# A change to a kernel

A Trainium2 kernel in raw Bass. Each change is traced through the code before it is run; then its result is given, and at the end why.

## The inputs

From the reference program:

~~~python
kernel_name = 'mk_adj_ffn_d1_adj_r2_1a37ab'
_drawn_inputs = setup_inputs
def setup_inputs(seed: int=0):
    np.random.seed(seed)
    _w = jnp.asarray
    def _rec_inputs():
        import jax
        import jax.numpy as jnp
        _gk = jax.random.key(seed)
        x = -0.0002422 + 1 * jax.random.normal(jax.random.fold_in(_gk, 1), (128, 128, 128), jnp.float32)
        _a = jax.random.bernoulli(jax.random.fold_in(_gk, 2), 0.125, (128, 128, 128))
        _a = jnp.logical_or(_a, jnp.swapaxes(_a, -1, -2))
        _a = jnp.logical_or(_a, jnp.eye(128, dtype=bool))
        adj = _a.astype(jnp.int32)
        return (x, adj)
    x, adj = _rec_inputs()
    def _L0_gnn_setup():
        import jax, jax.numpy as jnp
        import numpy as np
        NEG_INF = -9000000000000000.0
        LEAKY_SLOPE = 0.2
        key = jax.random.key(seed)
        k1, k2, k3, k4, k5, k6 = jax.random.split(key, 6)
        B, N, D = (256, 200, 128)
        hidden = jax.random.normal(k1, (B, N, D), dtype=jnp.float32)
        adj = jax.random.randint(k2, (B, N, N), 0, 5, dtype=jnp.int32)
        a0 = jax.random.normal(k3, (D,), dtype=jnp.float32)
        a1 = jax.random.normal(k4, (D,), dtype=jnp.float32)
        a2 = jax.random.normal(k5, (D,), dtype=jnp.float32)
        a3 = jax.random.normal(k6, (D,), dtype=jnp.float32)
        return {'hidden': hidden, 'adj': adj, 'a0': a0, 'a1': a1, 'a2': a2, 'a3': a3}
    _L0_gnn_all = _L0_gnn_setup()
    _L0_gnn_in = {k: v for k, v in _L0_gnn_all.items() if k in ('a0', 'a1', 'a2', 'a3')}
    del _L0_gnn_all
    def _L0_ffn_setup():
        import jax, jax.numpy as jnp
        import numpy as np
        D_MODEL = 128
        N_EXPERTS = 16
        HIDDEN = 256
        SCALE = 0.02
        key = jax.random.key(seed)
        ks = jax.random.split(key, 5)
        x = jax.random.normal(ks[0], (4, 4096, D_MODEL), dtype=jnp.float32)
        gate_w = jax.random.normal(ks[1], (D_MODEL, N_EXPERTS), dtype=jnp.float32) * SCALE
        gate_b = jnp.zeros((N_EXPERTS,), dtype=jnp.float32)
        w1 = jax.random.normal(ks[2], (N_EXPERTS, D_MODEL, HIDDEN), dtype=jnp.float32) * SCALE
        w2 = jax.random.normal(ks[3], (N_EXPERTS, D_MODEL, HIDDEN), dtype=jnp.float32) * SCALE
        w3 = jax.random.normal(ks[4], (N_EXPERTS, HIDDEN, D_MODEL), dtype=jnp.float32) * SCALE
        return {'x': x, 'gate_w': gate_w, 'gate_b': gate_b, 'w1': w1, 'w2': w2, 'w3': w3}
    _L0_ffn_all = _L0_ffn_setup()
    _L0_ffn_in = {k: v for k, v in _L0_ffn_all.items() if k in ('gate_w', 'gate_b', 'w1', 'w2', 'w3')}
    del _L0_ffn_all
    return {'x': x, 'adj': adj, 'L0_gnn_a0': _L0_gnn_in['a0'], 'L0_gnn_a1': _L0_gnn_in['a1'], 'L0_gnn_a2': _L0_gnn_in['a2'], 'L0_gnn_a3': _L0_gnn_in['a3'], 'L0_ffn_gate_w': _L0_ffn_in['gate_w'], 'L0_ffn_gate_b': _L0_ffn_in['gate_b'], 'L0_ffn_w1': _L0_ffn_in['w1'], 'L0_ffn_w2': _L0_ffn_in['w2'], 'L0_ffn_w3': _L0_ffn_in['w3']}
def setup_inputs(seed=0):
    import zlib
    import numpy as np
    out = dict(_drawn_inputs(seed))
    spreads = {'L0_ffn_gate_b': (0.0, 0.8)}
    factors = {'L0_ffn_gate_w': 8.0, 'L0_ffn_w1': 8.0, 'L0_ffn_w2': 8.0, 'L0_ffn_w3': 8.0}
    for name, (base, spread) in spreads.items():
        noise = np.random.default_rng([zlib.crc32(name.encode()), seed]).standard_normal(out[name].shape)
        drawn = base * np.exp(spread * noise) if base else spread * noise
        out[name] = jnp.asarray(drawn.astype(out[name].dtype))
    for name, factor in factors.items():
        out[name] = (out[name] * factor).astype(out[name].dtype)
    return out
~~~

## The kernel

This version passes the check below. Parts that the changes do not touch are left out, as marked.

~~~python
import concourse.bass as bass
from concourse import mybir
from contextlib import ExitStack
def gnn_then_moe(nc: bass.Bass, x, adj, a0, a1, a2, a3, gate_w, gate_b, w1, w2, w3, out):
    f32, bf16, i32, u32, u16 = (mybir.dt.float32, mybir.dt.bfloat16, mybir.dt.int32, mybir.dt.uint32,
                                mybir.dt.uint16)
    ALU, ACT, AX = mybir.AluOpType, mybir.ActivationFunctionType, mybir.AxisListType.X
    ds = bass.ds
    P = 128
    B, N, D = x.shape
    E, _, H = w1.shape
    K = 4
    T = 4
    G = B // T
    C = T * D
    TOP = 2
    EPS = 1e-5
    SLOPE = 0.2
    ROOT = 2.0 ** 28
    SQUARES = 2
    TOKENS = B * N
    HC = H // P
    ROW = D + 6
    ROW2 = ROW + D
    RSTD, SHIFT, G0, SLOT1, G1, DEST = range(D, ROW)
    GATE = [G0, G1]
    W2 = 2 * P
    EW = 2 * H + HC * D
    UNIT = 1024
    AREA = 18 * UNIT
    IDLE = AREA - 3 * W2
    ROWS = E // 2 * AREA
    UP = 2 * H
    S = 12
    SURE = (TOKENS - E * (W2 - 1)) // W2
    PAIRS = TOKENS // W2 - SURE
    TILES = SURE + E // 2 + PAIRS
    TURNS_EACH = TILES // S
    BITS = 18
    MARK = 1 << BITS
    NOWHERE = 1 << 26
    EARLY = G - 6
    EARLY_TURNS = (EARLY * T * P - E * (W2 - 1)) // W2 // S
    LAST = 5
    def spread(a, b):
        n, k = len(a) + len(b), len(a)
        return [a[(i + 1) * k // n - 1] if (i + 1) * k // n > i * k // n else b[i - i * k // n] for i in range(n)]
    wholes = [("whole", i) for i in range(SURE)]
    lones = [("lone", i) for i in range(E // 2)]
    mixed = [("mixed", i) for i in range(PAIRS)]
    first = EARLY_TURNS * S
    TILE = wholes[:first] + spread(mixed[:-LAST], spread(lones, wholes[first:])) + mixed[-LAST:]
    COPIES = [sum({"whole": 1, "lone": 0, "mixed": 2}[TILE[i][0]] for i in range(j % S, j + 1, S))
              for j in range(TILES)]
    HB, SB, XQ = 4, 6, 6
    T2 = 2 * T
    first_list = nc.dram_tensor("first_list", (ROWS, ROW), f32, kind="Internal").ap()
    second_list = nc.dram_tensor("second_list", (ROWS, ROW2), f32, kind="Internal").ap()
    x_v = x.rearrange("b n d -> n b d")
    adj_v = adj.rearrange("b n m -> n b m")
    table_row = nc.dram_tensor("table_row", (P, TOP), i32, kind="Internal").ap()
    out_rows = out.rearrange("b n d -> (b n) d")
    ctx = ExitStack()
    with ctx:
        def sb(name, shape, dt=f32):
            return ctx.enter_context(nc.sbuf_tensor(name, shape, dt))
        def pb(name, shape, dt=f32):
            return ctx.enter_context(nc.psum_tensor(name, shape, dt))
        def sem(name):
            return ctx.enter_context(nc.semaphore(name))
        X = sb("X", [P, XQ, C])
        wts = sb("wts", [P, E * EW])
        ident = sb("ident", [P, P])
        late = sb("late", [P, max((3 * K + 6) * C, S * 2 * UP)])
        hTa = late[:, (2 * K + 6) * C:(3 * K + 6) * C].rearrange("p (k c) -> p k c", k=K), \
            late[:, 0:K * C].rearrange("p (k c) -> p k c", k=K)
        score = late[:, K * C:(K + 1) * C]
        prob = late[:, (K + 1) * C:(K + 3) * C].rearrange("p (q c) -> p q c", q=2)
        adjt = late[:, (K + 3) * C:(K + 5) * C].bitcast(i32).rearrange("p (q c) -> p q c", q=2)
        adjb = late[:, (K + 5) * C:(K + 6) * C].bitcast(bf16)[:, 0:C]
        pen = late[:, (K + 6) * C:(2 * K + 6) * C].bitcast(bf16).rearrange("p (q k c) -> p q k c", q=2, k=K)
        minusb = sb("minusb", [P, P], bf16)
        stats = sb("stats", [P, 2, 2, T, 3])
        veps = sb("veps", [P, 2, 2, T])
        norm = sb("norm", [P, 2, 2, T, 2])
        shift = sb("shift", [P, SQUARES])
        minus_half = sb("minus_half", [P, 2, T])
        negmean = sb("negmean", [P, 2, T])
        h = sb("h", [P, HB, C])
        hT = sb("hT", [P, 2, C])
        acol = sb("acol", [P, K])
        probT = sb("probT", [P, C])
        negmax = sb("negmax", [P, 2, T])
        unused = sb("unused", [P, T])
        rowsum = sb("rowsum", [P, 2, T])
        rinv = sb("rinv", [P, 2, T])
        stage = sb("stage", [P, SB, T * ROW])
        x1T = sb("x1T", [P, C])
        mean = sb("mean", [P, P])
        gwc = sb("gwc", [P, E])
        scaled = sb("scaled", [P, T, E])
        gwt = sb("gwt", [P, E])
        gbias = sb("gbias", [P, E])
        logit = sb("logit", [P, T, E])
        best = sb("best", [P, T2, 8])
        bestix = sb("bestix", [P, T2, 8], u32)
        eiota = sb("eiota", [P, E])
        onehot = sb("onehot", [P, 2, T2, TOP * E], bf16)
        takensum = sb("takensum", [P, TOP * E])
        before = sb("before", [P, TOP * E], bf16)
        hit = sb("hit", [P, T2, TOP * E])
        nine = sb("nine", [P, E])
        up = sb("up", [P, E])
        upr = sb("upr", [P, E])
        odd = sb("odd", [P, E])
        base = sb("base", [P, TOP * E], bf16)
        unit = sb("unit", [P, P], bf16)
        slot = sb("slot", [P, SB, T], i32)
        gap = sb("gap", [P, 2, T2])
        e2 = sb("e2", [P, 2, T2])
        den = sb("den", [P, T2])
        dest = sb("dest", [P, B], i32)
        lower = sb("lower", [P, P], bf16)
        ones = sb("ones", [P, P], bf16)
        count = sb("count", [P, TOP, E])
        count_i = sb("count_i", [P, TOP, E], i32)
        full_i = sb("full_i", [P, TOP, E], i32)
        half_i = sb("half_i", [P, TOP, E], i32)
        units_i = sb("units_i", [P, TOP, E], i32)
        seq = sb("seq", [P, TOP, 3 * E])
        skip = sb("skip", [P, TOP, 3 * E])
        zeroE = sb("zeroE", [P, 3 * E])
        entry = sb("entry", [P, 3 * E])
        sign = sb("sign", [P, TOP, 3, E])
        place = sb("place", [P, TOP, 3, E])
        upto = sb("upto", [P, TOP, 3 * E])
        tileno = sb("tileno", [P, 1])
        parity_i = sb("parity_i", [P, 1], i32)
        swap = sb("swap", [P, 1])
        past = sb("past", [P, TOP, 3 * E])
        behind = sb("behind", [P, TOP, 3 * E])
        within = sb("within", [P, TOP, 3 * E])
        within2 = sb("within2", [P, TOP, 3 * E])
        within3 = sb("within3", [P, TOP, 3 * E])
        within4 = sb("within4", [P, TOP, 3 * E])
        mine = sb("mine", [P, TOP, 3 * E])
        myword = sb("myword", [P, TOP, 3 * E])
        which = sb("which", [P, TOP])
        idle = sb("idle", [P, TOP])
        word = sb("word", [P, TOP])
        table = sb("table", [P, TOP], i32)
        table_i = sb("table_i", [1, P, TOP], i32)
        steps_f = sb("steps_f", [P, TOP, E])
        lone_i = sb("lone_i", [P, TOP, E], i32)
        early = sb("early", [P, TOP, E])
        ecount_i = sb("ecount_i", [P, E], i32)
        efull_i = sb("efull_i", [P, E], i32)
        eupto = sb("eupto", [P, E])
        epast = sb("epast", [P, E])
        ebehind = sb("ebehind", [P, E])
        ewhich = sb("ewhich", [P, 1])
        ewithin = sb("ewithin", [P, E])
        estep = sb("estep", [P, E])
        eword = sb("eword", [P, E])
        emine = sb("emine", [P, E])
        emyword = sb("emyword", [P, E])
        etable = sb("etable", [P, 1])
        etable_i = sb("etable_i", [1, P], i32)
        fstart = sb("fstart", [P, TOP, E])
        left = sb("left", [1, S])
        left_f = sb("left_f", [1, S])
        real_i = sb("real_i", [1, S], i32)
        padrow = sb("padrow", [P, TOP, E], i32)
        padf = sb("padf", [P, TOP, E])
        pads = sb("pads", [P, TOP, E])
        padding = sb("padding", [P, 2, ROW2])
        TURNS = 4
        xin = sb("xin", [P, S, 2, ROW2])
        we = late[:, 0:S * 2 * UP].rearrange("p (u a c) -> p u a c", u=S, a=2)
        xT = sb("xT", [P, 2, W2])
        silu = sb("silu", [P, 2, HC * W2])
        hid = sb("hid", [P, 2, HC * W2])
        bank = [pb(f"bank{i}", [P, 512]) for i in range(4)]
        psS = pb("psS", [P, T, K * D])
        psT, psE, psO, psL = bank
        psG = [psS[:, 0, :], psS[:, 1, :]]
        psU = [psS[:, 2, :], psS[:, 3, :]]
        psX = [bank[0], bank[1]]
        psY = [bank[2], bank[3]]
        s_const = sem("s_const")
        s_const2 = sem("s_const2")
        s_base = sem("s_base")
        s_small = sem("s_small")
        s_x = [sem(f"s_xg{i}") for i in range(XQ)]
        s_adj = [sem(f"s_adj{i}") for i in range(2)]
        s_turn2 = sem("s_turn2")
        s_turn = sem("s_turn")
        s_w = sem("s_w")
        s_st1 = sem("s_st1")
        s_ve = sem("s_ve")
        s_rs = sem("s_rs")
        s_sh = sem("s_sh")
        s_neg = sem("s_neg")
        s_h = sem("s_h")
        s_hTp = sem("s_hTp")
        s_hT = sem("s_hT")
        s_hTa = sem("s_hTa")
        s_S = sem("s_S")
        s_adjb = sem("s_adjb")
        s_pen = sem("s_pen")
        s_squares = sem("s_squares")
        s_sel = sem("s_sel")
        s_nm = sem("s_nm")
        s_leaky = sem("s_leaky")
        s_prob = sem("s_prob")
        s_probTp = sem("s_probTp")
        s_probT = sem("s_probT")
        s_O = sem("s_O")
        s_rinv = sem("s_rinv")
        s_x1 = sem("s_x1")
        s_st2 = sem("s_st2")
        s_x1Tp = sem("s_x1Tp")
        s_x1T = sem("s_x1T")
        s_wmean = sem("s_wmean")
        s_gwc = sem("s_gwc")
        s_scaled = sem("s_scaled")
        s_L = sem("s_L")
        s_logit = sem("s_logit")
        s_best = sem("s_best")
        s_bestix = sem("s_bestix")
        s_dest = sem("s_dest")
        s_oh = sem("s_oh")
        s_cum = sem("s_cum")
        s_tsum = sem("s_tsum")
        s_before = sem("s_before")
        s_hit = sem("s_hit")
        s_gap = sem("s_gap")
        s_e2 = sem("s_e2")
        s_den = sem("s_den")
        s_g1 = sem("s_g1")
        s_g2 = sem("s_g2")
        s_slot = sem("s_slot")
        s_scat = [sem(f"s_scat{i}") for i in range(SB)]
        s_pad = sem("s_pad")
        s_count = sem("s_count")
        s_mid = sem("s_mid")
        s_padrow = sem("s_padrow")
        s_real = sem("s_real")
        s_tab = sem("s_tab")
        s_tabw = sem("s_tabw")
        s_table = sem("s_table")
        s_counted = sem("s_counted")
        s_ecount = sem("s_ecount")
        s_etab = sem("s_etab")
        s_etabT = sem("s_etabT")
        s_etable = sem("s_etable")
        s_lone = sem("s_lone")
        s_par = sem("s_par")
        s_padded = [sem(f"s_padded{r}") for r in range(TOP)]
        s_in = [sem(f"s_in{i}") for i in range(S)]
        s_we = [sem(f"s_we{i}") for i in range(S)]
        s_xn = [sem(f"s_xn{i}") for i in range(TURNS)]
        s_xTp = [sem(f"s_xTp{i}") for i in range(TURNS)]
        s_xT = [sem(f"s_xT{i}") for i in range(TURNS)]
        s_G = [sem(f"s_G{i}") for i in range(TURNS)]
        s_U = [sem(f"s_U{i}") for i in range(TURNS)]
        s_silu = [sem(f"s_silu{i}") for i in range(TURNS)]
        s_hid = [sem(f"s_hid{i}") for i in range(TURNS)]
        s_Y = [sem(f"s_Y{i}") for i in range(TURNS)]
        s_y = [sem(f"s_y{i}") for i in range(TURNS)]
        s_z = [sem(f"s_z{i}") for i in range(S)]
        CONSTS = 12
        AT = 2 * T * E
        def stage_v(p):
            return stage[:, p, :].rearrange("p (t c) -> p t c", t=T)
        def stage_pair(j):
            return stage[:, ds(2 * j % SB, 2), :].rearrange("p a (t c) -> p (a t) c", t=T)
        def wait(eng, s, value):
            if not isinstance(value, int) or value > 0:
                eng.wait_ge(s, value)
        def wait_apart(eng, *waits):
            waits = [(s, v if isinstance(v, int) else eng.snap(v)) for s, v in waits]
            eng.wait_ge(s_const, CONSTS)
            for s, value in waits:
                wait(eng, s, value)
        LAST_LAG = 6
        def steps(body):
            for s in range(-1, G + LAST_LAG):
                body(s, lambda lag: 0 <= s - lag < G)
        def to_send(s):
            if s < G + 2:
                return range(max(s - 7, 0), max(s - 6, 0))
            return {G + 2: range(0), G + 3: range(G - 5, G - 3), G + 4: range(G - 3, G - 2)}.get(s, range(G - 2, G))
        def pair(s, lag):
            return (s - lag) // 2 if 0 < s - lag < G and (s - lag) % 2 else None
        def norms(s):
            return slice(0 if s + 1 < G else 1, 2 if 0 <= s - 4 < G else 1)
        def tiles(eng, body, ahead, r, turns=1, between=None):
            first, end = r * TILES, (r + 1) * TILES
            def fixed(j):
                body(j // S, j % S, lambda d: first <= j + d < end)
            at, last = first // S + turns, (end - 2) // S
            for j in range(first - ahead, at * S):
                fixed(j)
                if between:
                    between(j)
            with eng.Fori(at, last) as n:
                for u in range(S):
                    body(n, u, lambda d: True)
            for j in range(last * S, end + 1):
                fixed(j)
        def wait_in(eng, n, u, d):
            wait(eng, s_in[(u + d) % S], (n + (u + d) // S + 1) * 32)
        def done(eng, sems, n, u, d):
            wait(eng, sems[(u + d) % TURNS], n * (S // TURNS) + (u + d) // TURNS + 1)
        block = ctx.enter_context(nc.Block())
        @block.sync
        def _(sp):
            def load_x(g):
                wait(sp, s_x1, g - XQ + 1)
                sp.dma_start(X[:, g % XQ, :].rearrange("p (t d) -> p t d", t=T),
                             x_v[:, ds(g * T, T), :]).then_inc(s_x[g % XQ], 16)
            def load_adj(g):
                wait(sp, s_squares, g - 1)
                sp.dma_start(adjt[:, g % 2, :].rearrange("p (t d) -> p t d", t=T),
                             adj_v[:, ds(g * T, T), :]).then_inc(s_adj[g % 2], 16)
            def load_expert(e):
                sp.dma_start(wts[:, ds(e * EW, H)], w1[ds(e, 1), :, :].rearrange("e d h -> d (e h)")
                             ).then_inc(s_w, 16)
                sp.dma_start(wts[:, ds(e * EW + H, H)], w2[ds(e, 1), :, :].rearrange("e d h -> d (e h)")
                             ).then_inc(s_w, 16)
                sp.dma_start(wts[:, ds(e * EW + 2 * H, HC * D)].rearrange("p (c o) -> p c o", c=HC),
                             w3[ds(e, 1), :, :].rearrange("e (c p) o -> p (e c) o", p=P)).then_inc(s_w, 16)
            load_x(0)
            load_adj(0)
            load_x(1)
            for k, a in enumerate((a0, a1, a2, a3)):
                sp.dma_start(acol[:, k:k + 1], a.rearrange("(d o) -> d o", o=1)).then_inc(s_small, 16)
            sp.dma_start(gwt[:, :], gate_w).then_inc(s_small, 16)
            sp.dma_start(gbias[:, :], gate_b.partition_broadcast(P)).then_inc(s_small, 16)
            for g in range(G):
                if g > 0:
                    load_adj(g)
                if g + 2 < G:
                    load_x(g + 2)
                if 0 <= g - 2 < E:
                    load_expert(g - 2)
                if g == E + 2:
                    sp.wait_ge(s_pad, 2)
                    for r, rows, width in ((0, first_list, ROW), (1, second_list, ROW2)):
                        sp.dma_start(rows[IDLE:IDLE + W2, :].rearrange("(p k) c -> p k c", k=2), padding[:, :, 0:width]
                                     ).then_inc(s_padded[r], 16)
            def early_word(r, j):
                return sp.value_load(etable_i[0:1, ds(2 * j, 1)])
            def unit_word(r, i):
                return sp.value_load(table_i[0:1, ds(i, 1), r])
            def whole_word(r, j):
                return unit_word(r, 2 * j)
            def lone_word(r, e):
                return sp.value_load(lone_i[0:1, r, e:e + 1])
            def rows_of(word):
                return nc.s_assert_within(word & (MARK - 1), 0, ROWS - W2,
                                          skip_runtime_bounds_check_because="places lie in their area")
            def copy_weights(word, u, a):
                e = (word >> BITS) & (E - 1)
                sp.dma_start(we[:, u, a, :], wts[:, ds(e * EW, UP)]).then_inc(s_we[u], 16)
            LISTS = ((first_list, ROW), (second_list, ROW2))
            def load_rows(r, word, u, a):
                rows, width = LISTS[r]
                sp.dma_start(xin[:, u, a, 0:width], rows[ds(rows_of(word), P), :]).then_inc(s_in[u], 16)
            def load_whole(r, word, u):
                rows, width = LISTS[r]
                sp.dma_start(xin[:, u, :, 0:width],
                             rows[ds(rows_of(word), W2), :].rearrange("(k p) c -> p k c", p=P)
                             ).then_inc(s_in[u], 16)
                sp.sem_inc(s_in[u], 16)
                copy_weights(word, u, 0)
            def load_tile(r, j):
                kind, i = TILE[j]
                u = j % S
                wait(sp, s_z[u], (r * TURNS_EACH + j // S) * 32)
                if kind == "whole":
                    load_whole(r, whole_word(r, i), u)
                for a in range(2):
                    if kind == "lone":
                        load_rows(r, lone_word(r, 2 * i + a), u, a)
                    if kind == "mixed":
                        word = unit_word(r, 2 * SURE + 2 * i + a)
                        load_rows(r, word, u, a)
                        copy_weights(word, u, a)
            def load_whole_turns(r, word_of):
                with sp.Fori(r * TURNS_EACH + 1, r * TURNS_EACH + EARLY_TURNS) as n:
                    for u in range(S):
                        sp.wait_ge(s_z[u], n * 32)
                        sp.sem_inc(s_turn, 1)
                        load_whole(r, word_of(r, (n - r * TURNS_EACH) * S + u), u)
            for i in range(SB):
                sp.wait_ge(s_scat[i], len(range(i, EARLY, SB)) * T * 16)
            sp.wait_ge(s_w, 3 * E * 16)
            sp.wait_ge(s_etable, 1)
            for u in range(S):
                load_whole(0, early_word(0, u), u)
            load_whole_turns(0, early_word)
            for i in range(SB):
                sp.wait_ge(s_scat[i], len(range(i, G, SB)) * T * 16)
            sp.wait_ge(s_table, 16)
            sp.wait_ge(s_lone, 1)
            sp.wait_ge(s_padded[0], (E + 1) * 16)
            sp.wait_ge(s_real, 1)
            for j in range(EARLY_TURNS * S, TILES - S):
                load_tile(0, j)
            real = [sp.value_load(real_i[0:1, u:u + 1], min_val=(TURNS_EACH - 1) * 32, max_val=TURNS_EACH * 32)
                    for u in range(S - LAST, S)]
            for j in range(TILES - S, TILES):
                load_tile(0, j)
            for u in range(S - LAST):
                sp.wait_ge(s_z[u], TURNS_EACH * 32)
            for u in range(LAST):
                sp.wait_ge(s_z[S - LAST + u], real[u])
                sp.sem_inc(s_turn, 1)
            for j in range(S):
                load_tile(1, j)
            load_whole_turns(1, whole_word)
            sp.wait_ge(s_padded[1], (E + 1) * 16)
            for j in range(EARLY_TURNS * S, TILES):
                load_tile(1, j)
            for u in range(S):
                sp.wait_ge(s_z[u], 2 * TURNS_EACH * 32)
        @block.gpsimd
        def _(pool):
            nc.gpsimd.memset(ident[:, :], 0.0).then_inc(s_const2, 1)
            nc.gpsimd.memset(ones[:, :], 1.0).then_inc(s_const2, 1)
            nc.gpsimd.memset(minus_half[:, :, :], -0.5).then_inc(s_const, 1)
            nc.gpsimd.memset(before[:, :], 0.0).then_inc(s_const, 1)
            for k in range(SQUARES):
                nc.gpsimd.memset(shift[:, k:k + 1], -ROOT * (k + 1)).then_inc(s_const, 1)
            nc.gpsimd.memset(zeroE[:, :], 0.0).then_inc(s_const, 1)
            nc.gpsimd.memset(padding[:, :, :], 0.0).then_inc(s_const2, 1)
            nc.gpsimd.iota(eiota[:, :], [[1, E]], base=0, channel_multiplier=0,
                           allow_small_or_imprecise_dtypes=True).then_inc(s_const, 1)
            nc.gpsimd.iota(tileno[:, :], [[0, 1]], base=0, channel_multiplier=1,
                           allow_small_or_imprecise_dtypes=True).then_inc(s_const, 1)
            nc.gpsimd.iota(entry[:, :], [[1, 3 * E]], base=0, channel_multiplier=0,
                           allow_small_or_imprecise_dtypes=True).then_inc(s_const2, 1)
            nc.gpsimd.iota(nine[:, :], [[9, E]], base=0, channel_multiplier=0,
                           allow_small_or_imprecise_dtypes=True).then_inc(s_const2, 1)
            nc.gpsimd.iota(odd[:, :], [[0, E // 2], [1, 2]], base=0, channel_multiplier=0,
                           allow_small_or_imprecise_dtypes=True).then_inc(s_const2, 1)
            nc.gpsimd.iota(dest[:, :], [[N, B]], base=0, channel_multiplier=1).then_inc(s_const, 1)
            nc.gpsimd.iota(parity_i[:, :], [[0, 1]], base=0, channel_multiplier=1).then_inc(s_par, 1)
            nc.gpsimd.memset(unit[:, :], 0.0).then_inc(s_const2, 1)
            pool.wait_ge(s_const2, 7)
            nc.gpsimd.memset(unit[0:1, :], float(UNIT)).then_inc(s_const, 1)
            nc.gpsimd.affine_select(out=ident[:, :], in_=ident[:, :], compare_op=ALU.not_equal, fill=1.0,
                                    base=0, pattern=[[-1, P]], channel_multiplier=1).then_inc(s_const, 1)
            nc.gpsimd.affine_select(out=lower[:, :], in_=ones[:, :], compare_op=ALU.is_gt, fill=0.0,
                                    base=0, pattern=[[1, P]], channel_multiplier=-1).then_inc(s_const, 1)
            nc.gpsimd.memset(padding[:, :, SLOT1:SLOT1 + 1].bitcast(i32), NOWHERE).then_inc(s_pad, 1)
            nc.gpsimd.memset(padding[:, :, DEST:DEST + 1].bitcast(i32), NOWHERE).then_inc(s_pad, 1)
            nc.gpsimd.memset(takensum[:, :], 0.0).then_inc(s_const, 1)
            def step(s, on):
                if on(5):
                    g = s - 5
                    wait(pool, s_scat[g % SB], g // SB * (T * 16))
                    pool.wait_ge(s_sh, s + 1)
                    nc.gpsimd.tensor_copy(stage_v(g % SB)[:, :, DEST].bitcast(i32), dest[:, ds(g * T, T)]
                                          ).then_inc(s_dest, 1)
                    nc.gpsimd.tensor_copy(stage_v(g % SB)[:, :, RSTD:SHIFT + 1], norm[:, (s + 1) % 2, 1, :, :]
                                          ).then_inc(s_dest, 1)
                if s < G + 4:
                    ln, b = norms(s), s % 2
                    wait(pool, s_st1, min(s + 2, G))
# ... lines 473 to 503 left out
            def first_out(n, u, on):
                if on(-1):
                    done(pool, s_y, n, u, -1)
                    pool.sem_inc(s_turn2, 1)
                    u = (u - 1) % S
                    for k in range(2):
                        pool.indirect_dma_start(
                            second_list[:, :],
                            bass.IndirectOffsetOnAxis(ap=xin[:, u, k, SLOT1:SLOT1 + 1].bitcast(i32), axis=0),
                            xin[:, u, k, :], None, bounds_check=ROWS - 1, oob_is_err=False
                        ).then_inc(s_z[u], 16)
            def second_out(n, u, on):
                if on(-1):
                    done(pool, s_y, n, u, -1)
                    pool.sem_inc(s_turn2, 1)
                    u = (u - 1) % S
                    for k in range(2):
                        pool.indirect_dma_start(
                            out_rows[:, :],
                            bass.IndirectOffsetOnAxis(ap=xin[:, u, k, DEST:DEST + 1].bitcast(i32), axis=0),
                            xin[:, u, k, 0:D], None, bounds_check=TOKENS - 1, oob_is_err=False
                        ).then_inc(s_z[u], 16)
# ... lines 526 to 530 left out
        def _(act):
            act.wait_ge(s_const, CONSTS)
            nc.scalar.activation(unused[:, :], minus_half[:, 0, :], ACT.Exp)
            def step(s, on):
                b = s % 2
                if on(0):
# ... lines 537 to 539 left out
                    wait(act, s_S, s - 1)
                    for k in range(SQUARES):
                        last = nc.scalar.activation(pen[:, s % 2, k, :], adjt[:, s % 2, :], ACT.Square,
                                                    scale=ROOT, bias=shift[:, k:k + 1])
# ... lines 544 to 588 left out
            def tile(n, u, on):
                w = u % 2
                if on(0):
                    done(act, s_hid, n, u, -2)
                    done(act, s_G, n, u, 0)
                    nc.scalar.activation(silu[:, w, :], psG[w], ACT.Silu).then_inc(s_silu[u % TURNS], 1)
                if on(1):
                    done(act, s_U, n, u, -1)
                    done(act, s_xTp, n, u, 1)
                    nc.scalar.activation(xT[:, 1 - w, :], psX[1 - w][:, 0:W2], ACT.Copy
                                         ).then_inc(s_xT[(u + 1) % TURNS], 1)
            def pad(r, rows, width, e):
                row = act.value_load(padrow[0:1, r, e:e + 1], min_val=0, max_val=ROWS - P)
                act.dma_start(rows[ds(row, P), :], padding[:, 0, 0:width]).then_inc(s_padded[r], 16)
# ... lines 603 to 620 left out
        def _(dve):
            v = nc.vector
            def constants():
                dve.wait_ge(s_const, CONSTS)
                for r in range(TOP):
                    v.tensor_scalar(sign[:, r, 0, :], odd[:, :], -2.0, 1.0, ALU.mult, ALU.add).then_inc(s_base, 1)
# ... lines 627 to 646 left out
            def places():
                dve.wait_ge(s_par, 1)
                dve.wait_ge(s_base, 9)
                link(v.tensor_scalar(parity_i[:, :], parity_i[:, :], 1, W2.bit_length() - 1, ALU.bitwise_and,
                                     ALU.logical_shift_left))
                v.tensor_scalar(swap[:, :], parity_i[:, :], -float(W2), None, ALU.add)
                link(v.scalar_tensor_tensor(nine[:, :], eiota[:, :], float(MARK), upr[:, :], ALU.mult, ALU.add))
                for r in range(TOP):
                    for a in (0, 1):
                        v.scalar_tensor_tensor(place[:, r, a, :], odd[:, :], swap[:, 0:1], nine[:, :], ALU.mult, ALU.add)
                    last = v.scalar_tensor_tensor(place[:, r, 2, :], odd[:, :], -float(P), nine[:, :], ALU.mult, ALU.add)
                link(last)
            links = [0]
            def link(ins):
                links[0] += 1
                ins.then_inc(s_mid, 1)
                dve.wait_ge(s_mid, links[0])
            def two_stats(b, ln, t, rows):
                return v.bn_stats(stats[:, b, ln, t:t + 2, :].rearrange("p t c -> p (t c)"), rows)
# ... lines 666 to 683 left out
            def step(s, on):
# ... lines 685 to 760 left out
                if on(0):
                    dve.wait_ge(s_adjb, s + 1)
                    wait(dve, s_S, s - 1)
                    for k in range(SQUARES, K):
                        last = v.tensor_scalar(pen[:, s % 2, k, :], adjb, float(k + 1), ROOT * ROOT,
                                               ALU.not_equal, ALU.mult)
# ... lines 767 to 893 left out
        def _(pe):
            mm = nc.tensor.matmul
            pe.wait_ge(s_const, CONSTS)
            def step(s, on):
                def turn_rows():
                    pe.wait_ge(s_h, s + 1)
                    wait(pe, s_hT, s)
                    for t in range(T):
                        last = nc.tensor.transpose(psT[:, t * D:(t + 1) * D], h[:, s % HB, t * D:(t + 1) * D],
                                                   ident[:, :])
                    last.then_inc(s_hTp, 1)
# ... lines 905 to 951 left out
                if pair(s, 5) is not None:
# ... lines 953 to 958 left out
                    LE = TOP * E
# ... lines 960 to 984 left out
            def expert(word):
                return (word >> BITS) & (E - 1)
            def experts_early(r, j):
                return [expert(pe.value_load(etable_i[0:1, ds(2 * j, 1)]))] * 2
            def experts_whole(r, j):
                return [expert(pe.value_load(table_i[0:1, ds(2 * j, 1), r]))] * 2
            def experts_of(r, j):
                kind, i = TILE[j]
                if kind == "lone":
                    return [2 * i, 2 * i + 1]
                if kind == "mixed":
                    return [expert(pe.value_load(table_i[0:1, ds(2 * SURE + 2 * i + a, 1), r])) for a in range(2)]
                return (experts_whole if r or j >= EARLY_TURNS * S else experts_early)(r, i)
            def weights_whole(r, n, u):
                wait(pe, s_we[u], (r * COPIES[TILES - S + u] + n - r * TURNS_EACH + 1) * 16)
                return [(we[:, u, 0, :], slice(0, W2))]
            def weights_of(r, j):
                kind, i = TILE[j]
                u, halves = j % S, (slice(0, P), slice(P, W2))
                if kind == "whole":
                    wait(pe, s_we[u], (r * COPIES[TILES - S + u] + COPIES[j]) * 16)
                    return [(we[:, u, 0, :], slice(0, W2))]
                if kind == "mixed":
                    wait(pe, s_we[u], (r * COPIES[TILES - S + u] + COPIES[j]) * 16)
                    return [(we[:, u, a, :], halves[a]) for a in range(2)]
                return [(wts[:, e * EW:e * EW + UP], halves[a]) for a, e in enumerate((2 * i, 2 * i + 1))]
# ... lines 1011 to 1047 left out
            def tile_at(r, j):
                tile(r, r * TURNS_EACH + j // S, j % S,
                     (lambda: weights_of(r, j)) if 0 <= j < TILES else None,
                     (lambda: experts_of(r, j - 1)) if j > 0 else None, j + 1 < TILES)
# ... lines 1052 to 1066 left out
_INS = ['x', 'adj', 'L0_gnn_a0', 'L0_gnn_a1', 'L0_gnn_a2', 'L0_gnn_a3', 'L0_ffn_gate_w', 'L0_ffn_gate_b',
        'L0_ffn_w1', 'L0_ffn_w2', 'L0_ffn_w3']
_OUTS = [((128, 128, 128), 'float32')]
def kernel(**inputs):
# ... lines 1071 to 1076 left out
    for name in _INS:
        a = _np.ascontiguousarray(inputs[name])
        arrays[f"in_{name}_dram"] = a
        args.append(nc.dram_tensor(f"in_{name}_dram", a.shape, _mybir.dt.from_np(a.dtype), kind="ExternalInput").ap())
    for i, (shape, dtype) in enumerate(_OUTS):
        dt = _mybir.dt.from_np(_np.dtype(dtype))
        args.append(nc.dram_tensor(f"out_{i}_dram", shape, dt, kind="ExternalOutput").ap())
# ... lines 1084 to 1088 left out
~~~

## The check

Each version is built for the chip and then run in the instruction-level simulator with its race detector on. The run must end, and the outputs must be finite and agree with the reference within bounds. A version can fail by a data race, a semaphore race, a deadlock, NaN or inf, wrong values, a read of memory that it has not written, or a refusal by the build. The simulator fills memory that was never written with NaN and refuses most reads of bytes that still belong to an earlier tile. The race detector takes semaphore waits and drains, with what follows from them, as order. Queue order serves between TensorE's matmuls and transposes, except in the row-tile case below; on another engine it does not order a compute instruction's write after an earlier compute instruction's read, whatever the distance. It also counts as data races, when nothing orders them, two engines on one PSUM bank and 32-partition quadrant, reads included; two matmuls from different row tiles of one tiling mode into one bank and quadrant; and two Pool instructions in which different Q7 cores both read or both write the same 16 partitions, the cores being counted from each operand's start partition. A wait on an engine's compute instruction covers its earlier compute instructions. Most reads of SBUF or PSUM bytes last written under another tensor's name are refused, padding included.

## Change 1, to the kernel above

~~~diff
--- before.py
+++ after.py
@@ -17,7 +17,7 @@
     EPS = 1e-5
     SLOPE = 0.2
     ROOT = 2.0 ** 28
-    SQUARES = 2
+    SQUARES = 1
     TOKENS = B * N
     HC = H // P
     ROW = D + 6
@@ -269,7 +269,7 @@
         s_Y = [sem(f"s_Y{i}") for i in range(TURNS)]
         s_y = [sem(f"s_y{i}") for i in range(TURNS)]
         s_z = [sem(f"s_z{i}") for i in range(S)]
-        CONSTS = 12
+        CONSTS = 11
         AT = 2 * T * E
         def stage_v(p):
             return stage[:, p, :].rearrange("p (t c) -> p t c", t=T)
~~~

### Trace

1. Hunks, in order.
 - `SQUARES = 2` becomes 1. It sizes `shift` ([P, 2] to [P, 1]), sets the trip count of the Pool `shift` memsets, sets ScalarE's `for k in range(SQUARES)` writes of `pen[:, s % 2, k, :]`, and starts VectorE's `range(SQUARES, K)`.
 - `CONSTS = 12` becomes 11. It is the value waited on `s_const` by ScalarE, VectorE, TensorE and `wait_apart`.

2. Does `s_const` still reach exactly 11? The Pool increments are: `minus_half` 1, `before` 2, one `shift` memset 3, `zeroE` 4, `eiota` 5, `tileno` 6, `dest` 7, `unit[0:1]` 8, the `ident` select 9, the `lower` select 10, `takensum` 11. With two shift memsets the same list gave 12, the old constant. The new wait is reachable and needs every increment, so no subset can meet it. The `pool.wait_ge(s_const2, 7)` gate counts `ident`, `ones`, `padding`, `entry`, `nine`, `odd` and `unit`. None of these depends on SQUARES. Closed.

3. Is `shift` still written wherever it is read? The Pool writes `shift[:, 0:1]` with -2^28. ScalarE reads `bias=shift[:, k:k + 1]` only for k = 0, after `act.wait_ge(s_const, CONSTS)`. Column 1 no longer exists and the printed loop does not name it. The [P, 1] fp32 operand is legal for ScalarE.

4. Is every slice of `pen` still written? K = 4. At step 0, parity 0: ScalarE writes k = 0 and VectorE writes k = 1, 2, 3. At step 1 the same happens in parity 1. At step 2 parity 0 returns. At step 127 parity 1 is written. The four slices are covered once each per step. Both loops still run at least once, so `last` is bound to k = 0 on ScalarE and k = 3 on VectorE. A wait on an engine's compute instruction covers its earlier compute instructions, so an increment on VectorE's last instruction would cover k = 1 too.

5. Can VectorE overwrite a slice 1 that is still being read? At step 2 it rewrites parity 0 after `wait(dve, s_S, s - 1)`, that is `s_S` at 1. At step 127 it waits for 126. ScalarE's former write of this slice stood behind `wait(act, s_S, s - 1)`, with the same semaphore and value. The wait is above the k loop, so it gates k = 1 as it gates k = 2. The write side is therefore protected exactly to the extent it was under ScalarE.

6. Are the inputs of the moved slice ready and held? VectorE reads `adjb` after `dve.wait_ge(s_adjb, s + 1)`: 1 at step 0, 128 at step 127. The read of `adjb` is the same view that k = 2 and 3 use. The next overwrite of `adjb` and the increment of `s_pen` are in omitted lines. A release on the final instruction still covers the additional earlier read. `adjt` is reloaded after `wait(sp, s_squares, g - 1)`. ScalarE now reads it once less for the squares, so the release from `last` does not come too soon for a removed read.

7. Does the consumer on TensorE wait for slice 1 from VectorE rather than from ScalarE? Slice 1 changes from the `s_squares` side to the VectorE side. The deciding TensorE lines are left out. If they wait for both before any penalty, or split at SQUARES, it holds. A literal 2 there could race. No printed line shows one, so this stays as a residual risk and not a finding.

8. Do the values agree? For k = 1 the old form gave 2^56·(adj − 2)^2: 4·2^56 for adj 0 and 2^56 for adj 1. The new form `(adjb != 2) * ROOT * ROOT` gives 2^56 for both. `adj` comes from a logical or cast to int32, so it holds only 0 and 1, and adj 2 would give 0 in both forms. The constant 2^56 is a power of two and exact in bf16. For adj = 1, k = 0 has penalty 0, while k = 1, 2, 3 have 2^56. For adj = 0 every k has 2^56, about 7.2e16. Even scaled by SLOPE 0.2 this is about 1.4e16, so its exponential is 0 beside a real score. The diagonal is 1, so every row has a real score. No value moves beyond the bounds.

9. Is the instruction legal? The extra `tensor_scalar` has the dtype, shape and memory of the k = 2 one: a bf16 SBUF input and a bf16 SBUF output with two immediates. `shift` shrinks by one fp32 column, so space does not grow.

10. Weighing: the constant count closes exactly, coverage is complete, and the values match for 0 and 1. The riskiest new access is VectorE's write of `pen[:, s % 2, 1, :]`. Its overwrite side is closed by `wait(dve, s_S, s - 1)`, while its reader's wait is unseen. The forecast is a pass, with a small chance of a race at that hidden reader.

Verdict before the run: it passes the check (chance of passing: 91 in 100).

### Result

The version passed the check. It also gave the right result on a Trainium2 chip.

## Why change 1 passed

A near version deadlocked:

~~~text
DeadlockException: Deadlock detected!
simulate(): machine quiescent with 27 timeline(s) still parked — deadlock:
  core 0 I-10197: parked on SemWait { wait: SyncWait { sync_type: semaphore, id: 100, ant_name: Some("s_const"), wait_mode: sem_ge_imm, wait_value: Some(12), wait_reg: None }, receive_overhead_ns: 12 }
  core 0 I-3829: parked on SemWait { wait: SyncWait { sync_type: semaphore, id: 115, ant_name: Some("s_st1"), wait_mode: sem_ge_imm, wait_value: Some(2), wait_reg: None }, receive_overhead_ns: 35 }
[cut]
~~~

From that version to this one:

~~~diff
--- before.py
+++ after.py
@@ -270,5 +270,5 @@
         s_y = [sem(f"s_y{i}") for i in range(TURNS)]
         s_z = [sem(f"s_z{i}") for i in range(S)]
-        CONSTS = 12
+        CONSTS = 11
         AT = 2 * T * E
         def stage_v(p):
~~~

For the wait to be met and to cover every increment that Pool gives `s_const`, `CONSTS` must equal their number; above it the wait cannot be met. With `SQUARES = 1` the loop `for k in range(SQUARES)` issues one `shift` memset. The increments are then `minus_half`, `before`, `shift`, `zeroE`, `eiota`, `tileno`, `dest`, `unit[0:1]`, the `ident` select, the `lower` select and `takensum`, which is 11. `CONSTS = 11` can be met, and only when all eleven have completed.

The near version differs only in keeping 12. Its message has I-10197 parked on `s_const` with `wait_value: Some(12)`, a value that eleven increments cannot reach. I-3829, parked on `s_st1` at 2, likely waits downstream of that; the message names neither engine nor cause for it.

The moved penalty slice holds too. VectorE's `range(SQUARES, K)` writes k = 1, 2, 3 after the `s_adjb` wait and after `wait(dve, s_S, s - 1)`, and for `adj` of 0 or 1 the slice still masks wherever `adj` is not 2.

The rule, that a semaphore wait needs its full count of increments, comes from the code and the message.

The trace in hindsight. The forecast was right. Step 2 decided it: its count of 11 and its seven `s_const2` increments recount correctly. Steps 4, 5 and 6 take the last step wrongly: "At step 127 parity 1 is written", "At step 127 it waits for 126" and "128 at step 127". `G = B // T` is 128 // 4 = 32, so the last step with `on(0)` is 31, with parity 1, an `s_S` wait of 30 and an `s_adjb` wait of 32. The conclusions drawn there survive. Step 6 and step 7 rested on left-out lines, the release of `adjb` and TensorE's wait before slice 1. The pass settles both for the checker, and the run on the chip gave the right result.

To carry over. When a change alters a loop count whose body increments a semaphore, recount every increment against the constant that the waits use. When loop work moves from one engine to another, check the new writer's own waits on its input and on the buffer's last reader.
